# A change to a kernel

A Trainium2 kernel in raw Bass. Each change is traced through the code before it is run; then its result is given, and at the end why.

## The inputs

From the reference program:

~~~python
kernel_name = 'mk_seq_postln_d1_jaxref_r4_309a5f'
~~~

The reference program's inputs, by name, type and shape:

~~~text
L0_attn_x: float32 [8, 512, 256]
L0_attn_in_proj_w: float32 [512, 256]
L0_attn_in_proj_b: float32 [512]
L0_attn_conv_w: float32 [256, 1, 4]
L0_attn_conv_b: float32 [256]
L0_attn_bc_w: float32 [32, 256]
L0_attn_bc_b: float32 [32]
L0_attn_dt_w: float32 [256, 256]
L0_attn_dt_b: float32 [256]
L0_attn_A_log: float32 [256, 16]
L0_attn_D: float32 [256]
L0_attn_out_w: float32 [256, 256]
L0_attn_out_b: float32 [256]
L0_attn_ln_g: float32 [256]
L0_attn_ln_b: float32 [256]
L0_ffn_router_weight: float32 [8, 256]
L0_ffn_router_bias: float32 [8]
L0_ffn_gate_up_proj: float32 [8, 1024, 256]
L0_ffn_gate_up_proj_bias: float32 [8, 1024]
L0_ffn_down_proj: float32 [8, 256, 512]
L0_ffn_down_proj_bias: float32 [8, 256]
~~~

## The kernel

This version passes the check below. Parts that the changes do not touch are left out, as marked.

~~~python
from contextlib import ExitStack
import numpy as np
import concourse.bass as bass
from concourse import mybir
F32 = mybir.dt.float32
F32R = mybir.dt.float32r
BF16 = mybir.dt.bfloat16
U32 = mybir.dt.uint32
I32 = mybir.dt.int32
ALU = mybir.AluOpType
ACT = mybir.ActivationFunctionType
AX = mybir.AxisListType
P = 128
SEQS, LEN, D = 8, 512, 256
TOKENS = SEQS * LEN
STATE, TAPS = 16, 4
HALVES = D // P
CHPG = P // STATE
GROUPS = D // CHPG
SLOTS = STATE
TT = LEN // P
# ... lines 22 to 29 left out
QUEUE = TOKENS + TILE
CH = INNER // P
KD = D // P
W_GU, W_D, W_B = KD * 2 * INNER, CH * D, 2 * CH + D
W_ALL = W_GU + W_D + W_B
class Seq:
    def __init__(self, half, off):
        self.off, self.half = off, half
        self.n = 2 * half + off
        self.p = off % 2
        self.use = half + off // 2
    def at(self, d):
        return Seq(self.half, self.off + d)
class Round:
    FIRST, LAST = -1, SEQS + 1
    LOOP = range(3, SEQS - 1)
    def __init__(self, seq, like):
        self.s, self.like = seq, like
        self.a = like + 1 < SEQS
        self.b = 0 <= like < SEQS
        self.c = 0 <= like - 1 < SEQS
        self.d = 0 <= like - 2 < SEQS
        self.next_b = 0 <= like + 1 < SEQS
        self.e = 0 <= like - 3 < SEQS - 1
        self.last = like == Round.LAST
    def blocks(self):
        d, a, c = self.d, self.a, self.c
        return (["tr0", "tr1", "rt"] * d + ["in0", "in1", "cv0"] * a + ["cnt"] * d + ["cv1"] * a + ["o0", "o1"] * c
                + ["bc", "dt0", "dt1", "in2", "in3"] * a)
    def block(self, name):
        start = sum(len(Round(Seq(0, i), i).blocks()) for i in range(Round.FIRST, self.like))
        k = start + self.blocks().index(name)
        turns = 0 if isinstance(self.s.half, int) else self.s.half - Round.LOOP.start // 2
        return k % 2, k // 2 + 1 + len(self.blocks()) * turns
def rounds(eng):
    lo, hi = Round.LOOP.start, Round.LOOP.stop
    for i in range(Round.FIRST, lo):
        yield Round(Seq(0, i), i)
    with eng.Fori(lo // 2, hi // 2) as half:
        for off in range(2):
            yield Round(Seq(half, lo % 2 + off), lo + off)
    for i in range(hi, Round.LAST + 1):
        yield Round(Seq(0, i), i)
def constants():
    p = np.arange(P)
    col = np.arange(P)
    c = {}
    c["pick"] = (p[:, None] < STATE) & (col[None, :] == CHPG * p[:, None] + CHPG - 1)
    c["b_or_c"] = p[:, None] // STATE == np.arange(2)[None, :]
    c["ident"] = p[:, None] == col[None, :]
    c["before"] = p[:, None] < col[None, :]
    c["ones"] = np.ones((P, P))
    e = np.arange(E)
    c["lower"] = np.broadcast_to(e[None, :] < e[:, None], (P, E, E))
    c["upper"] = np.broadcast_to(e[None, :] > e[:, None], (P, E, E))
    c["slot"] = np.broadcast_to(np.arange(TOPK)[:, None], (P, TOPK, E))
    c["queue"] = np.broadcast_to(e * QUEUE, (P, E))
# ... lines 87 to 91 left out
PLANNED = TILES + 2
CONSTANTS = constants()
class Steps:
    def __init__(self, eng, sem, use, per):
        self.eng, self.sem, self.base, self.per, self.k = eng, sem, use * per, per, 0
    def then(self, ins):
        self.k += 1
        ins.then_inc(self.sem, 1)
        self.eng.wait_ge(self.sem, self.base + self.k)
    def step(self, ins):
        self.k += 1
        k = self.k
        ins.then_inc(self.sem, 1)
        yield
        self.eng.wait_ge(self.sem, self.base + k)
# ... lines 107 to 112 left out
NW = 2 * D + D + D + 2 * STATE
FIRST_SMALL = (("ident", P), ("rate", GROUPS), ("b_bc", 2), ("b_or_c", 2), ("b_in", 4), ("b_conv", HALVES),
# ... lines 115 to 120 left out
def build(nc, ctx, ins, out):
    def sem(name):
        return ctx.enter_context(nc.semaphore(name))
    def sb(name, *shape, dt=F32, at=ctx):
        return at.enter_context(nc.sbuf_tensor(name, [P, *shape], dt))
# ... lines 126 to 130 left out
    def ps(name, cols, at=ctx):
# ... lines 132 to 134 left out
    bc_rows = nc.dram_tensor("bc_rows", [2, STATE, 2, LEN], F32).ap()
    GU = KD * 2 * INNER
    NWE = GU + CH * D
    total_rows = total[0:TOKENS, :].rearrange("(s t p) d -> s p t d", t=TT, p=P)
    out_rows = out.rearrange("s (t p) d -> s p t d", p=P)
    base = sb("base", E)
    small = sb("small", sum(int(np.prod(shape)) for _, *shape in SMALL))
    at, small_parts = 0, {}
    for name, *shape in SMALL:
        small_parts[name] = part(small, at, *shape)
        at += int(np.prod(shape))
    (ident, raw_rate, b_bc, b_or_c, b_in, b_conv, b_dt, skip, tap, wr, lower, upper, slot, c_queue, c_spill, token,
     ln_g, ln_b, b_router) = small_parts.values()
    FIRST_COLS = sum(int(np.prod(shape)) for _, *shape in FIRST_SMALL)
    scrap = sb("scrap", 3)
    neg_half = sb("neg_half", TT)
    expert_i = sb("expert_i", PLANNED, dt=I32)
    row_i = sb("row_i", PLANNED, dt=I32)
    base_i = sb("base_i", E, dt=I32)
    pairs_i = sb("pairs_i", 1, dt=I32)
    first_raw = sb("first_raw", W_ALL)
    first_wh = sb("first_wh", NWE, dt=F32R)
    first_wl = sb("first_wl", NWE, dt=F32R)
    first_rows = sb("first_rows", SUBS, ROW)
    one = ctx.enter_context(ExitStack())
    IN, DT_, OUT, BC = 0, 2 * D, 3 * D, 4 * D
    w = sb("w", KD, NW, at=one)
    taps = sb("taps", HALVES * TAPS, P, at=one)
    set_up = sb("set_up", 2 * P + D, at=one)
    c_before, ones_f, b_out = set_up[:, 0:P], set_up[:, P:2 * P], set_up[:, 2 * P:2 * P + D]
    reorder = sb("reorder", P, at=one)
    rate_t = sb("rate_t", HALVES, P, at=one)
    rate = sb("scan_rate", HALVES, STATE, at=one)
    skip_w = sb("skip_w", HALVES, P, at=one)
    before = sb("before", P, dt=BF16, at=one)
    ones = sb("ones", P, dt=BF16, at=one)
    A = KD * LEN
    xt = part(first_raw, 0, KD, LEN)
    x = sb("x", TT, D, at=one)
    xpad = part(first_raw, 2 * A, HALVES, TAPS - 1 + LEN)
    xc = [sb(f"xc{i}", HALVES, LEN, at=one) for i in range(2)]
    sg = [sb(f"sg{i}", HALVES, LEN, at=one) for i in range(2)]
# ... lines 177 to 183 stand in the diff
    b_bc2 = sb("b_bc2", 1, at=one)
    b_rest = sb("b_rest", D, at=one)
# ... lines 186 to 192 stand in the diff
    z = sb("z", TT, D, at=one)
    stats = sb("stats", 2, TT, 6, at=one)
    mv = sb("mv", 2, TT, 2, at=one)
    neg_mean = sb("neg_mean", 2, TT, at=one)
    rstd = sb("rstd", 2, TT, at=one)
    rows = [sb("rows0", TT, ROW, at=one), first_rows]
    x1t = sb("x1t", KD, LEN, at=one)
    logp = x1t
    lg = sb("lg", TT, E, at=one)
    cmp = sb("cmp", 2, TT, E, E, at=one)
    rank = sb("rank", TT, E, at=one)
    chosen = sb("chosen", TT + 1, E, dt=BF16, at=one)
    top = sb("top", TT, at=one)
    ex = sb("ex", TT, E, at=one)
    den = sb("den", 2, TT, at=one)
    place = sb("place", TT, E, at=one)
    spot = sb("spot", TT, TOPK, E, at=one)
    spot_sum = sb("spot_sum", TT, TOPK, at=one)
    index = [sb(f"index{i}", TT * TOPK, dt=U32, at=one) for i in range(2)]
    pone = ctx.enter_context(ExitStack())
    p_bank = [ps(f"p_bank{i}", 512, at=pone) for i in range(2)]
    p_u = ps("p_u", HALVES * LEN, at=pone)
    p_bu = ps("p_bu", 2 * LEN, at=pone)
    p_y = [ps(f"p_y{i}", LEN, at=pone) for i in range(2)]
    s_first, s_const, s_raw = sem("s_first"), sem("s_const"), sem("s_raw")
    s_set_dve, s_set_act, s_set_pool = sem("s_set_dve"), sem("s_set_act"), sem("s_set_pool")
    s_xt, s_x = sem("s_xt"), sem("s_x")
    bank_full = [sem(f"bank_full{i}") for i in range(2)]
    bank_read = [sem(f"bank_read{i}") for i in range(2)]
    s_silu, s_exp, s_log, s_rest0, s_rest, s_sum, s_dt, s_u = (
        sem(n) for n in ("s_silu", "s_exp", "s_log", "s_rest0", "s_rest", "s_sum", "s_dt", "s_u"))
    s_put = [sem(f"s_put{i}") for i in range(2)]
    s_rep = [sem(f"s_rep{i}") for i in range(RING)]
    s_order, s_decay, s_bu, s_state, s_read, s_added = (
        sem(n) for n in ("s_order", "s_decay", "s_bu", "s_state", "s_read", "s_added"))
    s_y = sem("s_y")
    s_norm, s_rstd, s_normed1, s_scaled, s_x1 = (sem(n) for n in ("s_norm", "s_rstd", "s_normed1", "s_scaled", "s_x1"))
    s_offset, s_t = sem("s_offset"), sem("s_t")
    s_route, s_rexp, s_chosen, s_index = (sem(n) for n in ("s_route", "s_rexp", "s_chosen", "s_index"))
    s_scrap = sem("s_scrap")
    s_left = sem("s_left")
    s_scat = [sem(f"s_scat{i}") for i in range(2)]
    s_total = [sem(f"s_total{i}") for i in range(2)]
    s_stats, s_residual = sem("s_stats"), sem("s_residual")
    NORM_STEPS, ROUTE_STEPS = 2, 13
    first_loads = [(w[:, k, 0:DT_], ins["weights"][k, :, 0:DT_]) for k in range(KD)]
    first_loads.append((small[:, 0:FIRST_COLS], ins["small"][:, 0:FIRST_COLS]))
    loads = [(w[:, k, DT_:NW], ins["weights"][k, :, DT_:NW]) for k in range(KD)]
    loads += [(reorder[:, :], ins["pick"]), (small[:, FIRST_COLS:], ins["small"][:, FIRST_COLS:]),
              (set_up[:, :], ins["set_up"])]
    FIRST_SETUP, SETUP = 16 * len(first_loads), 16 * len(loads)
    def after(eng, s, n):
        if not isinstance(n, int) or n > 0:
            eng.wait_ge(s, n)
    PAIRS = SLOTS // 2
    def arrived(eng, s, t):
        pair = t // 2
        eng.wait_ge(s_rep[pair % RING], 16 * (PAIRS // RING * s.n + pair // RING + 1))
    def of_state(t, which):
        return bc[t // 2 % RING][:, t % 2, which, :].unsqueeze(1).broadcast_to([P, 2, LEN])
    def flat(ap):
        return ap.rearrange("p a b -> p (a b)")
    def full(eng, r, name):
        bank, n = r.block(name)
        eng.wait_ge(bank_full[bank], n)
        return p_bank[bank], bank_read[bank]
    c_tile, past = part(flat(expo[:, :, :]), 0, PLANNED, E), part(flat(expo[:, :, :]), PLANNED * E, 2, PLANNED, E)
# ... lines 260 to 265 left out
    s_rows = [sem(f"s_rows{i}") for i in range(2)]
    s_tr, s_tok, s_share = sem("s_tr"), sem("s_tok"), sem("s_share")
    s_ends = sem("s_ends")
    s_tload, s_plan, s_tables, s_pad = sem("s_tload"), sem("s_plan"), sem("s_tables"), sem("s_pad")
    s_w = [sem(f"s_w{i}") for i in range(2)]
    s_wh, s_wl, s_bias = sem("s_wh"), sem("s_wl"), sem("s_bias")
    s_gu, s_down = sem("s_gu"), sem("s_down")
# ... lines 273 to 276 left out
    def plan(dve):
# ... lines 278 to 288 left out
        for i, edge in enumerate((upto, first)):
            last = dve.tensor_tensor(past[:, i, :, :], edge[:, :].unsqueeze(1).broadcast_to([P, PLANNED, E]),
                                     c_tile[:, :, :], ALU.is_le)
        steps.then(last)
# ... lines 293 to 309 left out
    def copy_weights(act, t, part):
        if part == 0:
            act.wait_ge(s_w[t.p], 16 * (t.use + 1))
            after(act, s_gu, CH * (t.n - 1))
        if part == 2:
            after(act, s_down, CH * (t.n - 1))
        at = slice(part * GU // 2, (part + 1) * GU // 2) if part < 2 else slice(GU, NWE)
        act.activation(wh[t.p][:, at], raw_w[t.p][:, at], ACT.Copy).then_inc(s_wh, 1)
    def rest_of_weights(dve, t, part):
        dve.wait_ge(s_wh, 3 * t.n + 1 + part)
        if part == 0:
            after(dve, s_gu, CH * (t.n - 1))
        if part == 2:
            after(dve, s_down, CH * (t.n - 1))
        at = slice(part * GU // 2, (part + 1) * GU // 2) if part < 2 else slice(GU, NWE)
        last = dve.tensor_tensor(wl[t.p][:, at], raw_w[t.p][:, at], wh[t.p][:, at].bitcast(F32), ALU.subtract)
        if part > 0:
            last.then_inc(s_wl, 1)
    def load_weights(sp, t):
        expert = sp.value_load(expert_i[0:1, bass.ds(t.n, 1)], min_val=0, max_val=E - 1)
        after(sp, s_wl, 2 * (t.n - 1))
        after(sp, s_bias, t.n - 1)
        sp.dma_start(raw_w[t.p][:, :], ins["w_experts"][bass.ds(expert, 1), :, :].rearrange("e p c -> (e p) c"))\
          .then_inc(s_w[t.p], 16)
    def load_rows(sp, t):
        row = sp.value_load(row_i[0:1, bass.ds(t.n, 1)], min_val=0, max_val=E * QUEUE)
        after(sp, s_tok, t.n - 1)
        after(sp, s_share, t.n - 1)
        after(sp, s_tr, KD * (t.n - 1))
# ... lines 339 to 347 left out
    def pe_stage1(pe):
        pe.wait_ge(s_first, FIRST_SETUP)
        def order_rate():
            pe.wait_ge(s_const, SETUP)
            for h in range(HALVES):
                mm = pe.transpose(p_y[h][0:STATE, 0:P], raw_rate[:, STATE * h:STATE * (h + 1)], ident[:, :])
            mm.then_inc(s_order, 1)
        def place_rate():
            pe.wait_ge(s_set_act, 1)
            for h in range(HALVES):
                for a in reversed(range(CHPG)):
                    shift = CHPG - 1 - a
                    mm = pe.matmul(p_u[0:P - shift, STATE * h:STATE * (h + 1)], reorder[0:STATE, shift:P],
                                   rate_t[0:STATE, h, STATE * a:STATE * (a + 1)], start=(a == CHPG - 1), stop=(a == 0),
                                   skip_group_check=True)
            mm.then_inc(s_order, 1)
        def block(r, name):
            bank, n = r.block(name)
            after(pe, bank_read[bank], n - 1)
            return p_bank[bank], bank_full[bank]
        def product(out, weight, rhs, stop=True):
            for k in range(KD):
                mm = pe.matmul(out, weight(k), rhs(k), start=(k == 0), stop=(k == KD - 1 and stop))
            return mm
        def columns(at, n):
            return lambda k: w[:, k, at:at + n]
        def project(r, m):
            bank, done = block(r, f"in{m}")
            if m == 0:
                pe.wait_ge(s_xt, 16 * (r.s.at(1).n + 1))
            product(bank[:, :], columns(IN + m * P, P), lambda k: xt[:, k, :]).then_inc(done, 1)
        def convolve(r, h, some):
            if r.like == Round.FIRST:
                pe.wait_ge(s_set_dve, 1)
            if 0 in some:
                bank, _ = block(r, f"cv{h}")
                src, n = r.block(f"in{h}")
                pe.wait_ge(bank_read[src], n)
            b, _ = r.block(f"cv{h}")
            for j in some:
                mm = pe.matmul(p_bank[b][:, :], taps[:, TAPS * h + j, :], xpad[:, h, j:j + LEN],
                               start=(j == 0), stop=(j == TAPS - 1))
            if TAPS - 1 in some:
                mm.then_inc(bank_full[b], 1)
        def from_xc(r, name, at, n):
            bank, done = block(r, name)
            if name == "bc":
                pe.wait_ge(s_silu, 2 * r.s.at(1).n + 1)
            product(bank[0:n, :], columns(at, n), lambda k: xc[r.s.at(1).p][:, k, :]).then_inc(done, 1)
        def sum_states(s, t):
            n = SLOTS * s.n + t
            if t == 0:
                after(pe, s_y, s.n)
                for h in range(HALVES):
                    pe.matmul(p_y[h][:, :], skip_w[:, h, :], xc[s.p][:, h, :], start=True, stop=False)
            pe.wait_ge(s_read, n + 1)
            for h in range(HALVES):
                mm = pe.matmul(p_y[h][:, :], ident[:, :], read[:, t % 4, h, :], start=False, stop=(t == SLOTS - 1))
            mm.then_inc(s_added, 1)
        def project_out(r, b):
            bank, done = block(r, f"o{b}")
            s = r.s.at(-1)
            if b == 0:
                pe.wait_ge(s_y, s.n + 1)
            for i in range(2):
                to = bank[:, i * D:(i + 1) * D]
                at = (2 * b + i) * P
                product(to, lambda k: y[:, k, at:at + P], columns(OUT, D), stop=False)
                mm = pe.matmul(to, ones[0:3, :], b_parts[0:3, :], start=False, stop=True)
            mm.then_inc(done, 1)
        def transpose_rows(r, k):
            bank, done = block(r, f"tr{k}")
            s = r.s.at(-2)
            pe.wait_ge(s_x1, s.n + 1)
            for t in range(TT):
# ... lines 423 to 434 left out
        def count(r):
            bank, done = block(r, "cnt")
            pe.wait_ge(s_chosen, r.s.at(-2).n + 1)
            pe.matmul(bank[:, 0:(TT + 1) * E], before[:, :], flat(chosen[:, :, :]), start=True, stop=False,
# ... lines 439 to 442 left out
                               chosen[:, t:t + 1, :].broadcast_to([P, n, E]), start=False, stop=(t == TT - 1),
                               skip_group_check=True)
            mm.then_inc(done, 1)
        for r in rounds(pe):
            for t in range(SLOTS):
                if t < 2 and r.c:
                    sum_states(r.s.at(-1), SLOTS - 2 + t)
                if r.d and t == 0:
                    transpose_rows(r, 0)
                    transpose_rows(r, 1)
                if r.d and t == 1:
                    route(r)
                if r.a and t == 2:
                    project(r, 0)
                    project(r, 1)
                if r.a and t == 3:
                    convolve(r, 0, range(TAPS))
                if r.d and t == 3:
                    count(r)
                if r.a and t in (4, 5):
                    half = TAPS // 2 * (t - 4)
                    convolve(r, 1, range(half, half + TAPS // 2))
                if r.c and t in (6, 7):
                    project_out(r, t - 6)
                if r.like == Round.FIRST and t == 5:
                    order_rate()
                if r.a and t == 8:
                    from_xc(r, "bc", BC, 2 * STATE)
                    for i in range(HALVES):
                        from_xc(r, f"dt{i}", DT_ + i * P, P)
                if r.like == Round.FIRST and t == 9:
                    place_rate()
                if r.a and t in (10, 11):
                    project(r, t - 8)
                if t >= 2 and r.b:
                    if t == 2 and r.like == 0:
                        pe.wait_ge(s_set_dve, SET_DVE)
                    sum_states(r.s, t - 2)
    def act_stage1(act):
        act.wait_ge(s_first, FIRST_SETUP)
        def rate_rows():
            act.wait_ge(s_order, 1)
            for h in range(HALVES):
                last = act.activation(rate_t[0:STATE, h, :], p_y[h][0:STATE, 0:P], ACT.Copy)
            last.then_inc(s_set_act, 1)
        def rate_exp():
            act.wait_ge(s_order, 2)
            act.activation(flat(rate[:, :, :]), p_u[:, 0:GROUPS], ACT.Exp).then_inc(s_set_act, 1)
        def store_in(r, m):
            s = r.s.at(1)
            bank, done = full(act, r, f"in{m}")
            if m == 2:
                after(act, s_y, s.n - 1)
            to = xpad[:, m, TAPS - 1:TAPS - 1 + LEN] if m < 2 else sg[s.p][:, m - 2, :]
            act.activation(to, bank[:, :], ACT.Identity, bias=b_in[:, m:m + 1]).then_inc(done, 1)
        def store_conv(r, h):
            s = r.s.at(1)
            bank, done = full(act, r, f"cv{h}")
            after(act, s_added, SLOTS * (s.n - 2) + 1)
            act.activation(xc[s.p][:, h, :], bank[:, :], ACT.Identity, bias=b_conv[:, h:h + 1]).then_inc(done, 1)
        def silu(r):
            s = r.s.at(1)
            for name in ("cv0", "cv1"):
                bank, n = r.block(name)
                act.wait_ge(bank_read[bank], n)
            act.activation(flat(xc[s.p][:, :, :]), flat(xc[s.p][:, :, :]), ACT.Silu).then_inc(s_silu, 1)
        def silu_gate(r):
            s = r.s.at(1)
            for name in ("in2", "in3"):
                bank, n = r.block(name)
                act.wait_ge(bank_read[bank], n)
            act.activation(flat(sg[s.p][:, :, :]), flat(sg[s.p][:, :, :]), ACT.Silu).then_inc(s_silu, 1)
        def store_dt(r, h):
            bank, done = full(act, r, f"dt{h}")
            if h == 0 and r.b:
                act.wait_ge(s_dt, r.s.n + 1)
            act.activation(relu[:, h, :], bank[:, :], ACT.Relu, bias=b_dt[:, h:h + 1])
            act.activation(expo[:, h, :], bank[:, :], ACT.Abs, bias=b_dt[:, h:h + 1]).then_inc(done, 1)
        def softplus(r):
            s = r.s.at(1)
            bank, n = r.block("dt1")
            act.wait_ge(bank_read[bank], n)
            act.activation(flat(expo[:, :, :]), flat(expo[:, :, :]), ACT.Exp, scale=-1.0).then_inc(s_exp, 1)
            act.wait_ge(s_exp, s.n + 1)
            if r.like == Round.FIRST:
                rate_exp()
            act.activation(flat(rest[:, :, :]), flat(expo[:, :, :]), ACT.Identity, bias=1.0).then_inc(s_t, 1)
            if r.d:
                full(act, r, "rt")
            act.activation(flat(logp[:, :, :]), flat(expo[:, :, :]), ACT.Ln, bias=1.0).then_inc(s_log, 1)
        def store_bc(r):
            s = r.s.at(1)
            bank, done = full(act, r, "bc")
            if r.b:
                act.wait_ge(s_put[r.s.p], 16 * (r.s.use + 1))
            if r.like == Round.FIRST:
                act.wait_ge(s_set_dve, 2)
# ... lines 540 to 550 stand in the diff
            after(act, s_residual, s.n - 1)
            act.dma_start(x[:, :, :], ins["x"][bass.ds(s.n, 1), :, :].rearrange("s (t p) d -> (s p) t d", p=P))\
               .then_inc(s_x, 16)
        def start_total(r):
            s = r.s.at(-1)
            act.wait_ge(s_x1, s.n + 1)
            act.dma_start(total_rows[bass.ds(s.n, 1), :, :, :].rearrange("s p t d -> (s p) t d"),
                          rows[s.p][:, :, 0:D]).then_inc(s_total[s.p], 16)
        def apply_norm(s, which, to, done):
            act.wait_ge(s_rstd, 4 * s.n + 2 * which + 2)
            for t in range(TT):
                last = act.activation(to[:, t, 0:D], z[:, t, :], ACT.Identity, bias=neg_mean[:, which, t:t + 1],
                                      scale=rstd[:, which, t:t + 1])
            last.then_inc(done, 1)
        def second_norm(r):
            s = r.s.at(-1)
            after(act, s_left, s.n)
            apply_norm(s, 1, rows[s.p], s_x1)
        def store_x1t(r, k):
            bank, done = full(act, r, f"tr{k}")
            act.wait_ge(s_sum, SEQS if not r.a else r.s.n + 1)
            act.activation(x1t[:, k, :], bank[:, :], ACT.Copy).then_inc(done, 1)
        def router_exp(r):
            s = r.s.at(-2)
            act.wait_ge(s_rexp, 2 * s.n + 1)
            act.activation(flat(ex[:, :, :]), flat(ex[:, :, :]), ACT.Exp).then_inc(s_rexp, 1)
        for r in rounds(act):
            for t in range(SLOTS):
                if r.d and t == 3:
                    router_exp(r)
                if r.a and t == 6:
                    store_conv(r, 1)
                    silu(r)
                if r.a and t == 9:
                    softplus(r)
                if r.a and t in (11, 12):
# ... lines 587 to 598 stand in the diff
                if r.a and t == 2:
                    store_in(r, 0)
                    store_in(r, 1)
                if r.a and t == 3:
                    store_conv(r, 0)
                if r.like == Round.FIRST and t == 6:
                    rate_rows()
                if r.a and t == 8:
                    store_bc(r)
                    store_dt(r, 0)
                    store_dt(r, 1)
                if r.c and t == 9:
                    apply_norm(r.s.at(-1), 0, z, s_normed1)
                if r.b and t == 14:
                    load_x(r)
                if r.c and t == 14:
# ... lines 615 to 621 stand in the diff
            dve.tensor_scalar(taps[:, i, :], ident[:, :], tap[:, i // TAPS, i % TAPS:i % TAPS + 1], None, ALU.mult)
        for h in range(2):
            last = dve.memset(xpad[:, h, 0:TAPS - 1], 0.0)
        last.then_inc(s_set_dve, 1)
        steps = Steps(dve, s_raw, 0, 10)
        steps.then(dve.tensor_tensor(b_bc[:, :], b_bc[:, :], b_or_c[:, :], ALU.mult))
        dve.tensor_reduce(b_bc2[:, :], b_bc[:, :], AX.X, ALU.add).then_inc(s_set_dve, 1)
        dve.wait_ge(s_const, SETUP)
        steps.then(dve.tensor_tensor(b_rest[:, :], b_out[:, :], ln_b[:, :], ALU.subtract))
        steps.then(dve.memset(b_parts[:, :], 0.0))
        for i in range(3):
            steps.then(dve.tensor_copy(b_part[:, :], b_rest[:, :]))
            if i < 2:
                steps.then(dve.tensor_tensor(b_rest[:, :], b_rest[:, :], b_part[:, :], ALU.subtract))
            steps.then(dve.scalar_tensor_tensor(b_parts[:, :], b_part[:, :], ident[:, i:i + 1], b_parts[:, :],
                                                ALU.mult, ALU.add))
    def dve_setup_rest(dve):
        dve.memset(neg_half[:, :], -0.5)
        dve.tensor_copy(base[:, :], c_queue[:, :])
        dve.tensor_copy(before[:, :], c_before)
        dve.tensor_copy(ones[:, :], ones_f)
        dve.memset(scrap[:, 2:3], 0.0).then_inc(s_left, 1)
        dve.memset(chosen[:, :, :], 0.0)
        for h in range(HALVES):
            dve.tensor_scalar(skip_w[:, h, :], ident[:, :], skip[:, h:h + 1], None, ALU.mult)
# ... lines 647 to 654 stand in the diff
    def dve_stage1(dve):
        dve_setup(dve)
        def softplus_rest(r):
            s = r.s.at(1)
            dve.wait_ge(s_t, s.n + 1)
            dve.scalar_tensor_tensor(flat(rest[:, :, :]), flat(rest[:, :, :]), -1.0, flat(expo[:, :, :]),
                                     ALU.add, ALU.subtract).then_inc(s_rest, 1)
            dve.wait_ge(s_log, s.n + 1)
            dve.tensor_tensor(flat(relu[:, :, :]), flat(relu[:, :, :]), flat(logp[:, :, :]), ALU.add).then_inc(s_sum, 1)
        def scan_inputs(r):
            s = r.s.at(1)
            dve.wait_ge(s_sum, s.n + 1)
            dve.wait_ge(s_rest, s.n + 1)
            dve.tensor_tensor(flat(dt[s.p][:, :, :]), flat(relu[:, :, :]), flat(rest[:, :, :]), ALU.subtract).then_inc(s_dt, 1)
        def drive(r):
            s = r.s.at(1)
            dve.wait_ge(s_dt, s.n + 1)
            dve.wait_ge(s_silu, 2 * s.n + 1)
            after(dve, s_bu, SLOTS * s.n)
            dve.tensor_tensor(p_u[:, :], flat(dt[s.p][:, :, :]), flat(xc[s.p][:, :, :]), ALU.mult).then_inc(s_u, 1)
        def weigh_inputs(r, t):
            s = r.s
            if t == 0:
                dve.wait_ge(s_u, s.n + 1)
            arrived(dve, s, t)
            after(dve, s_state, SLOTS * s.n + t)
            dve.tensor_tensor(p_bu[:, :].rearrange("p (a b) -> p a b", a=2), p_u[:, :].rearrange("p (a b) -> p a b", a=2),
                              of_state(t, 0), ALU.mult).then_inc(s_bu, 1)
        def scan(s, t):
            n = SLOTS * s.n + t
# ... lines 685 to 691 stand in the diff
            dve.wait_ge(s_added, SLOTS * (s.n + 1))
            dve.wait_ge(s_silu, 2 * s.n + 2)
            for h in range(HALVES):
                last = dve.tensor_tensor(y[:, h, :], p_y[h][:, :], sg[s.p][:, h, :], ALU.mult)
            last.then_inc(s_y, 1)
        def add_input(r, b):
            s = r.s.at(-1)
            bank, done = full(dve, r, f"o{b}")
            if b == 0:
                dve.wait_ge(s_offset, s.n + 1)
            dve.tensor_tensor(flat(z[:, 2 * b:2 * b + 2, :]), bank[:, :], flat(x[:, 2 * b:2 * b + 2, :]), ALU.add)\
               .then_inc(done, 1)
        def statistics(s, which):
            for t in range(TT):
                last = dve.bn_stats(stats[:, which, t, :], z[:, t, :])
            last.then_inc(s_stats, 1)
        def moments(s, which):
            steps = Steps(dve, s_norm, 2 * s.n + which, NORM_STEPS)
            dve.wait_ge(s_stats, 2 * s.n + which + 1)
            dve.memset(scrap[:, 0:1], 0.0)
            for t in range(TT):
                last = dve.bn_aggr(mv[:, which, t, :], stats[:, which, t, :])
            yield from steps.step(last)
            dve.tensor_scalar(mv[:, which, :, 1], mv[:, which, :, 1], EPS, None, ALU.add)
# ... lines 716 to 723 left out
        def residual(r):
            s = r.s.at(-1)
            dve.wait_ge(s_scaled, s.n + 1)
            dve.tensor_tensor(flat(z[:, :, :]), flat(z[:, :, :]), flat(x[:, :, :]), ALU.add).then_inc(s_residual, 1)
            dve.wait_ge(s_residual, s.n + 1)
# ... lines 729 to 748 left out
        def weigh_experts(r, steps):
# ... lines 750 to 758 left out
            yield from steps.step(dve.tensor_scalar(token[:, :], token[:, :], float(LEN), None, ALU.add))
# ... lines 760 to 771 left out
        for r in rounds(dve):
            for t in range(SLOTS):
                if r.like == Round.FIRST and t == 2:
# ... lines 775 to 786 left out
                if r.last and t == 0:
                    make_padding(dve)
                if r.last and t == 4:
# ... lines 790 to 792 left out
                if r.d and t == 5:
                    weave(weigh_experts(r, route_steps), places(r, route_steps))
                    assert route_steps.k == ROUTE_STEPS
                    dve.tensor_copy(index[r.s.at(-2).p][:, :], flat(spot_sum[:, :, :])).then_inc(s_index, 1)
# ... lines 797 to 803 left out
                if r.like == Round.FIRST and t == 11:
# ... lines 805 to 809 left out
                if r.a and t == SLOTS - 1:
# ... lines 811 to 813 left out
    def pool_stage1(pool):
        pool.wait_ge(s_set_dve, SET_DVE)
        def read_state(s, t):
            n = SLOTS * s.n + t
            pool.wait_ge(s_state, n + 1)
            after(pool, s_added, n - 3)
            pool.tensor_tensor(read[:, t % 4, :, :], state[t % 4][:, :, :], of_state(t, 1), ALU.mult).then_inc(s_read, 1)
# ... lines 821 to 826 left out
        def scale(r):
# ... lines 828 to 836 left out
        def scatter(s, some):
            if 0 in some:
                pool.wait_ge(s_index, s.n + 1)
                after(pool, s_scrap, s.n)
# ... lines 841 to 845 left out
        def while_scanning(r, t):
            pool.wait_ge(s_bu, SLOTS * r.s.n + t + 1)
# ... lines 848 to 853 left out
            if r.c and t == 12:
                pool.wait_ge(s_residual, r.s.at(-1).n + 1)
# ... lines 856 to 865 left out
        for r in rounds(pool):
            for t in range(SLOTS):
# ... lines 868 to 873 left out
                if t == 0 and r.c:
                    read_state(r.s.at(-1), SLOTS - 1)
# ... lines 876 to 883 left out
                if r.c and t == 10:
                    scale(r)
                if r.c and t == 13:
                    power(r.s.at(-1), 1)
            if r.last:
                scatter(r.s.at(-2), range(9, TT * TOPK))
    def sp_stage1(sp):
        def load_sequence(r):
            s = r.s.at(1)
            if r.like > Round.FIRST:
                bank, n = Round(r.s.at(-1), r.like - 1).block("in3")
                sp.wait_ge(bank_full[bank], n)
            sp.dma_start(xt[:, :, :], ins["x_t"][bass.ds(s.n, 1), :, :].rearrange("s (k p) l -> (s p) k l", p=P))\
              .then_inc(s_xt, 16)
        def put(r):
            s = r.s.at(1)
            after(sp, s_read, SLOTS * (s.n - 1))
            bank, n = r.block("bc")
            sp.wait_ge(bank_read[bank], n)
            sp.dma_start(bc_rows[s.p, :, :, :].rearrange("n i l -> i n l"), bc_out[0:2 * STATE, :]).then_inc(s_put[s.p], 16)
        def replicate(s, pair):
            if pair == 0:
                sp.wait_ge(s_put[s.p], 16 * (s.use + 1))
            after(sp, s_read, SLOTS * s.n + 2 * (pair - RING + 1))
            rows_of = bc_rows[s.p, 2 * pair:2 * pair + 2, :, :]
            sp.dma_start(bc[pair % RING][:, :, :, :], rows_of.unsqueeze(0).broadcast_to([P, 2, 2, LEN]))\
              .then_inc(s_rep[pair % RING], 16)
        for i in range(Round.FIRST, SEQS):
            r = Round(Seq(0, i), i)
            if r.a:
                load_sequence(r)
            if r.like == Round.FIRST:
                for to, src in first_loads:
                    sp.dma_start(to, src).then_inc(s_first, 16)
                for to, src in loads:
                    sp.dma_start(to, src).then_inc(s_const, 16)
            for pair in range(PAIRS):
                if r.b:
                    replicate(r.s, pair)
            if r.a:
                put(r)
    with nc.Block() as block:
        @block.tensor
        def _(pe):
            pe_stage1(pe)
        @block.scalar
        def _(act):
            act_stage1(act)
            for i in range(3):
                copy_weights(act, Seq(0, 0), i)
        @block.vector
        def _(dve):
            dve_stage1(dve)
            plan(dve)
            for i in range(2):
                rest_of_weights(dve, Seq(0, 0), i)
        @block.gpsimd
        def _(pool):
            pool_stage1(pool)
        @block.sync
        def _(sp):
            sp_stage1(sp)
            sp.wait_ge(s_dt, SEQS)
            sp.dma_start(c_tile.rearrange("p a b -> p (a b)"), ins["tile"]).then_inc(s_tload, 16)
            sp.wait_ge(s_ends, 2)
            write_spare_rows(sp)
            sp.wait_ge(s_ends, 3)
# ... lines 951 to 983 left out
    s_scrap2 = sem("s_scrap2")
    s_xh, s_xl = sem("s_xh"), sem("s_xl")
    s_up, s_clip, s_a, s_ah, s_al = (sem(n) for n in ("s_up", "s_clip", "s_a", "s_ah", "s_al"))
    s_o, s_scaled_o = sem("s_o"), sem("s_scaled_o")
    s_add = [sem(f"s_add{i}") for i in range(2)]
# ... lines 989 to 992 left out
    def tiles(eng, last_p):
        for k in range(2):
            yield Seq(0, k)
        with eng.Fori(1, last_p + 1) as pair:
            for k in range(2):
                yield Seq(pair, k)
    def pe_stage2(pe):
        last_p = last_pair(pe)
        def transpose_tile(t):
            pe.wait_ge(s_rows[t.p], 16 * (t.use + 1))
            after(pe, s_xl, KD * t.n)
# ... lines 1004 to 1007 left out
        def up_projection(t, i):
# ... lines 1009 to 1012 left out
            after(pe, s_up, n - 1)
# ... lines 1014 to 1020 left out
        def down_projection(t, i):
            n = CH * t.n + i
            if i == 0:
                pe.wait_ge(s_wl, 2 * t.n + 2)
                after(pe, s_o, 2 * t.n)
# ... lines 1026 to 1048 left out
    def act_stage2(act):
        last_p = last_pair(act)
        def copy_tile(t, k):
            act.wait_ge(s_tr, KD * t.n + k + 1)
            if k == 0:
                after(act, s_gu, CH * (t.n - 1))
            act.activation(xh[t.p][:, k, :], p_x[k][:, :], ACT.Copy).then_inc(s_xh, 1)
        def read_gate(t, i):
# ... lines 1057 to 1060 left out
            after(act, s_a, n - 1)
            act.activation(gate_v[i % 2][:, :], p_g[i % 2][:, :], ACT.Silu, bias=bias[t.p][:, 0, i:i + 1], scale=ALPHA)
# ... lines 1063 to 1065 left out
        def copy_product(t, i):
            n = CH * t.n + i
            act.wait_ge(s_a, n + 1)
            after(act, s_down, n - CH + 1)
# ... lines 1070 to 1074 left out
        def weigh_output(t):
            act.wait_ge(s_share, t.n + 1)
            for a in range(SUBS):
                if a % 2 == 0:
                    act.wait_ge(s_o, 2 * t.n + a // 2 + 1)
                last = act.activation(o_v[t.p][:, a, :], o_v[t.p][:, a, :], ACT.Copy, scale=share[t.p][:, a:a + 1])
            last.then_inc(s_scaled_o, 1)
# ... lines 1082 to 1109 left out
    def dve_stage2(dve):
# ... lines 1111 to 1133 left out
        def copy_tokens(t):
            dve.wait_ge(s_rows[t.p], 16 * (t.use + 1))
            after(dve, s_add[t.p], ADDS * t.use)
# ... lines 1137 to 1167 left out
    def pool_stage2(pool):
        last_p = last_pair(pool)
        def add_output(t):
            if t.off != 0 or not isinstance(t.half, int):
                last = t.at(-1)
                pool.wait_ge(s_add[last.p], ADDS * (last.use + 1))
            pool.wait_ge(s_tok, t.n + 1)
            pool.wait_ge(s_scaled_o, t.n + 1)
            after(pool, s_scrap2, t.n)
# ... lines 1177 to 1219 left out
    s_sums = [sem(f"s_sums{i}") for i in range(SEQS)]
    s_stats3, s_mv3, s_eps3, s_pow3, s_rstd3, s_normed, s_store = (
        sem(n) for n in ("s_stats3", "s_mv3", "s_eps3", "s_pow3", "s_rstd3", "s_normed", "s_store"))
    with nc.Block() as block:
# ... lines 1224 to 1230 left out
        def _(dve):
            for s in range(SEQS + 2):
                if s < SEQS:
                    dve.wait_ge(s_sums[s], 16)
                    for t in range(TT):
                        last = dve.bn_stats(stats3[:, s, t, :], sums[s][:, t, :])
                    last.then_inc(s_stats3, 1)
                if 0 <= s - 1 < SEQS:
                    dve.wait_ge(s_stats3, s)
                    for t in range(TT):
                        last = dve.bn_aggr(mv3[:, s - 1, t, :], stats3[:, s - 1, t, :])
                    last.then_inc(s_mv3, 1)
# ... lines 1243 to 1255 left out
        def _(act):
            for s in range(SEQS):
                act.wait_ge(s_rstd3, s + 1)
                for t in range(TT):
                    last = act.activation(sums[s][:, t, :], sums[s][:, t, :], ACT.Identity,
                                          bias=neg_mean3[:, s, t:t + 1], scale=rstd3[:, s, t:t + 1])
                last.then_inc(s_normed, 1)
# ... lines 1263 to 1265 left out
def kernel(**inputs):
# ... lines 1267 to 1274 left out
    small = {
        **CONSTANTS,
        "wr": np.ascontiguousarray(i["ffn_router_weight"].T.reshape(KD, P, E).transpose(1, 0, 2)),
        "rate": np.ascontiguousarray(i["A_log"].reshape(GROUPS, P).T),
# ... lines 1279 to 1282 left out
        "b_bc": np.ascontiguousarray(np.tile(i["bc_b"].reshape(2, STATE), (1, CHPG)).T),
# ... lines 1284 to 1305 left out
    out = nc.dram_tensor("out", (SEQS, LEN, D), F32, kind="ExternalOutput").ap()
# ... lines 1307 to 1309 left out
~~~

## The check

Each version is built for the chip and then run in the instruction-level simulator with its race detector on. The run must end, and the outputs must be finite and agree with the reference within bounds. A version can fail by a data race, a semaphore race, a deadlock, NaN or inf, wrong values, a read of memory that it has not written, or a refusal by the build. The simulator fills memory that was never written with NaN and refuses most reads of bytes that still belong to an earlier tile. The race detector takes semaphore waits and drains, with what follows from them, as order. Queue order serves between TensorE's matmuls and transposes, except in the row-tile case below; on another engine it does not order a compute instruction's write after an earlier compute instruction's read, whatever the distance. It also counts as data races, when nothing orders them, two engines on one PSUM bank and 32-partition quadrant, reads included; two matmuls from different row tiles of one tiling mode into one bank and quadrant; and two Pool instructions in which different Q7 cores both read or both write the same 16 partitions, the cores being counted from each operand's start partition. A wait on an engine's compute instruction covers its earlier compute instructions. Most reads of SBUF or PSUM bytes last written under another tensor's name are refused, padding included.

## Change 1, to the kernel above

~~~diff
--- before.py
+++ after.py
@@ -177,7 +177,7 @@
     relu = part(first_raw, A, HALVES, LEN)
     expo = sb("expo", HALVES, LEN, at=one)
     rest = sb("rest", HALVES, LEN, at=one)
-    RING = 4
+    RING, AHEAD = 4, 4
     bc = [part(tile, 0, 2, 2, LEN).bitcast(F32) for tile in (first_wh, first_wl)]
     bc += [sb(f"bc{i}", 2, 2, LEN, at=one) for i in range(2, RING)]
     bc_out = sb("bc_out", LEN, at=one)
@@ -186,7 +186,7 @@
     b_part = sb("b_part", D, dt=BF16, at=one)
     b_parts = sb("b_parts", D, dt=BF16, at=one)
     dt = [sb(f"dt{i}", HALVES, LEN, at=one) for i in range(2)]
-    decay = [sb(f"decay{i}", 2, LEN, at=one) for i in range(2)]
+    decay = [sb(f"decay{i}", 2, LEN, at=one) for i in range(AHEAD)]
     state = [sb(f"state{i}", 2, LEN, at=one) for i in range(4)]
     read = sb("read", 4, 2, LEN, at=one)
     y = sb("y", HALVES, LEN, at=one)
@@ -540,11 +540,11 @@
             act.activation(bc_out[0:2 * STATE, :], bank[0:2 * STATE, :], ACT.Identity, bias=b_bc2[0:2 * STATE, 0:1])\
                .then_inc(done, 1)
         def decays(s, t):
-            after(act, s_state, SLOTS * s.n + t - 1)
+            after(act, s_state, SLOTS * s.n + t - AHEAD + 1)
             if t == 0:
                 act.wait_ge(s_dt, s.n + 1)
             for h in range(HALVES):
-                act.activation(decay[t % 2][:, h, 1:LEN], dt[s.p][:, h, 1:LEN], ACT.Exp, scale=rate[:, h, t:t + 1])\
+                act.activation(decay[t % AHEAD][:, h, 1:LEN], dt[s.p][:, h, 1:LEN], ACT.Exp, scale=rate[:, h, t:t + 1])\
                    .then_inc(s_decay, 1)
         def load_x(r):
             s = r.s
@@ -587,12 +587,14 @@
                     store_in(r, t - 9)
                 if r.a and t == 14:
                     silu_gate(r)
-                if r.b and t < SLOTS - 1:
-                    decays(r.s, t + 1)
                 if r.like == Round.FIRST and t == SLOTS - 1:
                     act.wait_ge(s_set_dve, SET_DVE)
-                if r.next_b and t == SLOTS - 1:
-                    decays(r.s.at(1), 0)
+                    for i in range(AHEAD - 2):
+                        decays(r.s.at(1), i)
+                if r.b and t < SLOTS - AHEAD + 2:
+                    decays(r.s, t + AHEAD - 2)
+                if r.next_b and r.b and t >= SLOTS - AHEAD + 2:
+                    decays(r.s.at(1), t - SLOTS + AHEAD - 2)
                 if r.d and t == 0:
                     store_x1t(r, 0)
                     store_x1t(r, 1)
@@ -615,7 +617,7 @@
                     second_norm(r)
                 if r.c and t == 15:
                     start_total(r)
-    SET_DVE = 4
+    SET_DVE = 5
     def dve_setup(dve):
         dve.wait_ge(s_first, FIRST_SETUP)
         for i in range(HALVES * TAPS):
@@ -647,8 +649,9 @@
         for h in range(2):
             last = dve.memset(rows[h][:, :, :], 0.0)
         last.then_inc(s_set_dve, 1)
-        for h in range(2):
-            dve.memset(decay[h][:, :, 0:1], 0.0)
+        for i in range(AHEAD):
+            last = dve.memset(decay[i][:, :, 0:1], 0.0)
+        last.then_inc(s_set_dve, 1)
     def negate_rate(dve):
         dve.wait_ge(s_set_act, 2)
         dve.tensor_scalar(rate[:, :, :], rate[:, :, :], -1.0, None, ALU.mult).then_inc(s_set_dve, 1)
@@ -685,7 +688,7 @@
             dve.wait_ge(s_bu, n + 1)
             dve.wait_ge(s_decay, 2 * n + 2)
             after(dve, s_read, n - 3)
-            dve.tensor_tensor_scan(flat(state[t % 4][:, :, :]), flat(decay[t % 2][:, :, :]), p_bu[:, :],
+            dve.tensor_tensor_scan(flat(state[t % 4][:, :, :]), flat(decay[t % AHEAD][:, :, :]), p_bu[:, :],
                                    0.0, ALU.mult, ALU.add).then_inc(s_state, 1)
         def gate(r):
             s = r.s.at(-1)
~~~

### Trace

1. Hunks in order.
 - `RING, AHEAD = 4, 4`: a new constant; the ring of `bc` is unchanged.
 - `decay`: two SBUF buffers become four, each `[128, 2, 512]` fp32.
 - `decays`: the `s_state` threshold and the slot index become functions of `AHEAD`.
 - `act_stage1` loop: decays are issued two slots ahead, with a prologue of two in the FIRST round and two for the next sequence at t = 14, 15.
 - `SET_DVE` goes from 4 to 5.
 - `dve_setup_rest`: the memset of column 0 runs over four buffers and increments `s_set_dve`.
 - `scan`: reads `decay[t % AHEAD]`.

2. Does each decay get issued exactly once and in order? In FIRST (like −1), at t = 15, `for i in range(AHEAD - 2)` issues t = 0, 1 of sequence 0. `r.b` is false there, so both other branches stay quiet. In like 0, t = 0..13 satisfies `t < SLOTS - AHEAD + 2` = 14 and issues 2..15; then t = 14, 15 issue 0, 1 of sequence 1. A looped round (like 3 or 4) does the same with `r.s.at(1)`. In like 7, t = 0..13 issues 2..15, and `next_b` is false, so nothing follows. In like 8 and 9, `r.b` is false. That is 16 per sequence, 128 in all, each with two increments of `s_decay`.

3. Does the scan's wait still name its own decay? `dve.wait_ge(s_decay, 2 * n + 2)`: for n = 0 the value is 2, after both halves of decay 0; for n = 17 it is 36, after decay 1 of sequence 1. Issue order on ScalarE is n order, and the Trainium skill's PSUM page calls its queue strict FIFO. The wait matches the right pair even when two further pairs have been counted. The writer and reader indices agree: both use `t % 4`, and 16 is a multiple of 4, so the slot continues across sequences.

4. Can ScalarE overwrite a slot that a scan still reads? Decay n goes into the slot of n − 4. Scan n − 4 raises `s_state` to n − 3, and the new wait is `SLOTS * s.n + t - AHEAD + 1` = n − 3. For n = 0..3 the value is at most 0 and `after` skips it, because the slots are fresh. n = 4 waits for 1, which is scan 0. n = 16 waits for 13, which is scan 12, the last reader of slot 0. In the loop n is an expression; its smallest value there is 16·3 + 2 − 3 = 47, positive. The write after read is closed by that line.

5. Who writes column 0 of slots 2 and 3? `decays` writes only `1:LEN`. The memset now has `for i in range(AHEAD)`, so all four get zero at `[:, :, 0:1]`. Is that ordered before the scan reads it on the same engine? The Trainium skill says a VectorE pipeline flush does not make a same-engine read after write safe. The chain is this: the last memset increments `s_set_dve`, ScalarE waits `SET_DVE` before its first decay, and the scan waits `s_decay`. A wait on an engine's compute instruction covers its earlier compute instructions, so all four memsets are covered.

6. Does 5 equal the number of increments? Printed ones: `xpad` memset (1), `b_bc2` reduce (2), `rows` memset (3), new decay memset (4), `negate_rate` (5). The old constant of 4 equals the list without the new one. `negate_rate` waits `s_set_act` 2, whose second increment is `rate_exp`, inside `softplus` at t = 9 of FIRST. Its call site is left out. The smaller waits, 1 in `convolve` and 2 in `store_bc`, concern increments before the inserted one, so neither meaning shifts. All increments come from VectorE. PE, Pool and ScalarE use the name `SET_DVE`, which is assigned before the stage functions are called. Since ScalarE waits for all five, the negated `rate` is also there.

7. Does waiting for `s_dt` one slot earlier make a cycle? At t = 14, ScalarE reaches `act.wait_ge(s_dt, s.n + 1)` for the next sequence before `load_x` and `second_norm`. `scan_inputs` needs `s_sum` and `s_rest`, fed by `softplus` at t = 9. Its predecessors on VectorE include scans up to at most 15, whose decays were issued by ScalarE at t ≤ 13. `silu_gate` at t = 14 stands before the new decays in the loop, so `s_silu` is not held back either. `store_in` for in2 and in3, at 11 and 12, is past.

8. Could what is held behind the wait be needed by VectorE first? `second_norm` gives `s_x1`, used by PE in `transpose_rows` of the next round and by `start_total`. `load_x` gives `s_x`, which is wanted for `add_input` in the next round through `s_offset`. Even if Pool stopped on `s_x` at slots 14 or 15, scan 15 needs `s_read` only up to n − 3, that is reads through t = 12. No printed wait closes a circle; the exact slot of `scan_inputs` is in left-out lines.

9. Do earlier decays collide with `dt`? `dt` has two buffers. `scan_inputs` for sequence s writes `dt[s.p]`, last read on ScalarE by decay 15 of s − 2. VectorE has waited `s_decay` for that in scan 15 of s − 2. The decays of s at t = 0 wait `s_dt`, and those at t = 1 follow on the same queue behind that wait. The buffer of the running sequence is the other parity, so t = 14, 15 disturb nothing.

10. Operands and space. The exp still reads SBUF with a `[P, 1]` scale; the scan has one SBUF and one PSUM input, both from partition 0. Growth is 2 × 4096 = 8192 bytes per partition. The total cannot be formed exactly, because E, ROW and INNER are left out. With INNER = 512, the smallest that holds `xpad` in `first_raw` (3078 words against 3336), and E = 8, a size at which `c_tile` and `past` fit `expo`, the visible tensors come to roughly 188 KB against about 213 KB. That leaves a margin well above the growth.

11. Weighing: no fault was found. The riskiest new access is ScalarE's write of `decay[t % AHEAD]`, closed by `after(act, s_state, SLOTS * s.n + t - AHEAD + 1)`. The zero column is closed by the new increment together with `SET_DVE = 5`. The remaining doubts are the unseen slot of `scan_inputs` and the space total. The forecast is that the version runs to the end with the same values.

Verdict before the run: it passes the check (chance of passing: 91 in 100).

### Result

The version failed with a data race.

~~~text
RaceCondition: Single-core race (core 0)
READ(x) without proper synchronization with prior op WRITE(x) that updates s_x to 128, but this READ only waited on s_x >= 112. The prior op is SDMA packets on HWDGE queue of Activation (qActDynamicHW) engines 0,1,2,3,4,5,6,7,8,9,10,11,12,13,14,15 (#13 on engine 0).
Prior Instruction I-1762 : ACT DMACopy wait:S[s_residual]>=6 out=[dt.float32@x_set:[[1024, 128], [256, 4], [1, 256]]] in=[dt.float32@in_x_set+917504:[[256, 128], [32768, 4], [1, 256]]] queue=qActDynamicHW mode=Copy oob_is_err=True cce_op=AluOpType.bypass single_packet=False ant_dge_precooked=True  update:S[s_x]+=16
Current Instruction I-3285 : DVE TensorTensor wait:S[s_scaled]>=7 out=[dt.float32@z_set:[[1024, 128], [1, 1024]]] in=[dt.float32@z_set:[[1024, 128], [1, 1024]], dt.float32@x_set:[[1024, 128], [1, 1024]]] op=AluOpType.add  update:S[s_residual]++1
~~~

## Trying a fix

The prior op is `load_x` of sequence 7: 917504 = 7·512·256, `s_x` to 128, wait `s_residual` >= 6. The current op is `residual` of sequence 6, waiting `s_scaled` >= 7; its order reaches only `s_x` 112, the load it needs. Six residuals cover sequences 0 to 5, so `after(act, s_residual, s.n - 1)` never protected this read. Before the change, decay 15 at t = 14 waited `s_state` 126, covering scan 13 and likely the residual ahead of it. The hunk moving decays two slots ahead issues decay 15 at t = 13, waiting only 124; round 7 has no `next_b` decay at t = 14, whose `s_dt` wait likely hid the gap earlier. The load must wait for residual n − 1, count n. Waiting there names the real reader and keeps `AHEAD`. No printed sibling shows this slip.

~~~diff
--- before.py
+++ after.py
@@ -549,5 +549,5 @@
         def load_x(r):
             s = r.s
-            after(act, s_residual, s.n - 1)
+            after(act, s_residual, s.n)
             act.dma_start(x[:, :, :], ins["x"][bass.ds(s.n, 1), :, :].rearrange("s (t p) d -> (s p) t d", p=P))\
                .then_inc(s_x, 16)
~~~

Load 7 now waits `s_residual` >= 7, which sequence 6's `residual` supplies; load 0 still skips the wait. The next increment follows `s_offset` of the new load, so the count is unambiguous. The risk is a cycle at t = 14, but all sixteen decays and the first norm are already issued, and the old scan wait likely demanded the same progress. No space is added. Another ordering once lent by the later decay wait could still surface in left-out lines. Chance of passing: 88 in 100.

The patched version passed the check.

The pass confirms that waiting for residual n − 1 orders the load after the last reader of `x`, and shows no cycle or second fault under the check; the patched version was not run on a chip. It cures the fault and gives up only an overlap that was never safe. `AHEAD` stays 4. The slot of `residual`, what hid the gap in earlier rounds, and `s_offset` following the new load are guesses at left-out lines.

## Why change 1 failed

The rule comes from the check: order between these two engines needs a semaphore wait, and the one buffer `x` may be refilled only after its last reader. Before the change the scan wait in front of `load_x` likely lent that order. The Trainium skill likewise says that engines synchronize only through semaphores, so on a chip the next sequence's rows could replace those being added (not run).

The trace in hindsight. Step 8 is where the trace went wrong. It reached `load_x` but asked only about deadlock: "No printed wait closes a circle". No step asked what orders the overwrite of `x` after its last reader. Steps 1 and 4 recorded the weaker `s_state` threshold but tested it only against `decay`, assuming that it protected nothing else.

The printed code shows one buffer `x` and a `residual` that reads it for `r.s.at(-1)`. Pool's `s_residual` wait at t == 12 hints that `residual` comes late, close to the load at t = 14.

Step 8 also miscounts: scan 15 waits for a count of n − 3, so it covers reads through t = 11, not 12. Step 11 is right that the write of `decay` and the zero column are closed, but "no fault was found" and its forecast are false: the access at risk was the overwrite of `x`, which it does not list.

To carry over. When a change loosens or moves a wait on one queue, list every later instruction on that queue, DMA starts included, and check that the waits still in front of it, its own or earlier ones on that queue, order it after the last reader of what it overwrites and after the writer of what it reads. Do this also for each round in which guarded branches drop out, as the `next_b` branch does in round 7 here.
